# A change to a kernel

A Trainium2 kernel in raw Bass. Each change is traced through the code before it is run; then its result is given, and at the end why.

## The inputs

From the reference program:

~~~python
kernel_name = 'mk_flamingo_gated_d2_seqx_r4_4f5c08'
~~~

The reference program's inputs, by name, type and shape:

~~~text
x: float32 [8, 100, 256]
ctx_1024: float32 [8, 361, 256]
g_xattn: float32 [2]
g_ffn: float32 [2]
L0_xattn_w_ref: float32 [256, 512]
L0_xattn_b_ref: float32 [512]
L0_xattn_w_attn: float32 [256, 768]
L0_xattn_b_attn: float32 [768]
L0_xattn_w_proj: float32 [256, 256]
L0_xattn_b_proj: float32 [256]
L0_ffn_clip_x: float32 [1]
L0_ffn_clip_down: float32 [1]
L0_ffn_w_gate: float32 [704, 256]
L0_ffn_w_up: float32 [704, 256]
L0_ffn_w_down: float32 [256, 704]
L1_xattn_w_q: float32 [256, 256]
L1_xattn_b_q: float32 [256]
L1_xattn_w_k: float32 [256, 256]
L1_xattn_b_k: float32 [256]
L1_xattn_w_v: float32 [256, 256]
L1_xattn_b_v: float32 [256]
L1_xattn_w_o: float32 [256, 256]
L1_xattn_b_o: float32 [256]
L1_ffn_gate_w: float32 [256, 8]
L1_ffn_gate_b: float32 [8]
L1_ffn_w1: float32 [8, 256, 1024]
L1_ffn_b1: float32 [8, 1024]
L1_ffn_w2: float32 [8, 1024, 256]
L1_ffn_b2: float32 [8, 256]
~~~

## The kernel

This version passes the check below. Parts that the changes do not touch are left out, as marked.

~~~python
from contextlib import ExitStack
import concourse.bass as bass
from concourse import mybir
ALU = mybir.AluOpType
ACT = mybir.ActivationFunctionType
F32 = mybir.dt.float32
F16 = mybir.dt.float16
X = mybir.AxisListType.X
XY = mybir.AxisListType.XY
P = 128
WS = 16.0
MAGIC = 12582912.0
# ... lines 13 to 15 left out
def flamingo(nc, x, ctx_seq, g_xattn, g_ffn,
# ... lines 17 to 20 left out
    B, T, D = x.shape
    TC = ctx_seq.shape[1]
    NT = B * T
    H = 16
    DH = D // H
    KC = D // P
    NTILE = -(-NT // P)
    LAST = NT - (NTILE - 1) * P
    FULL = NTILE - 1
    S0 = T + TC
    NI = w_gate.shape[0]
    NIB = -(-NI // P)
    LASTI = NI - (NIB - 1) * P
    E = w1.shape[0]
    DF = w1.shape[2]
    FC = DF // P
    CH = -(-TC // 3)
    CSZ = [CH, (TC - CH) // 2, (TC - CH) // 2]
    COFF = [0, CSZ[0], CSZ[0] + CSZ[1]]
    KROWS = 4 * DH
    SCALE = DH ** -0.5 / (WS * WS)
    CTX_BIAS = -2.0
    VW = DH + 1
    HM = H // 2
    HG = 4
    GW = HG * VW
    VS = GW + VW
    WIDE0 = 512
    TT = [(t * P, P if t < FULL else LAST) for t in range(NTILE)]
    xf = x.rearrange("b t d -> (b t) d")
    of = out.rearrange("b t d -> (b t) d")
    q_dram = nc.dram_tensor("q_scratch", (H, DH, 4, NT), F16, kind="Internal").ap()
    sk_dram = nc.dram_tensor("own_key_scratch", (H, DH, 4, NT), F16, kind="Internal").ap()
    k_dram = [nc.dram_tensor(f"k{l}_scratch", (B, H, DH, 4, TC), F16, kind="Internal").ap() for l in range(2)]
    v1_dram = nc.dram_tensor("v1_scratch", (B, CH, 3 * H * VW), F32, kind="Internal").ap()
    top = ExitStack()
    with top:
        def sb(name, shape, dt=F32, es=top):
            return es.enter_context(nc.sbuf_tensor(name, shape, dt))
        def sem(name):
            return top.enter_context(nc.semaphore(name))
        PS = top.enter_context(nc.psum_tensor("PS", [P, 8, 512], F32))
# ... lines 63 to 69 stand in the diff
        xTh = sb("xTh", [P, KC, NT], F16)
        xTl = sb("xTl", [P, KC, NT], F16)
        ident = sb("ident", [P, P])
        ones = sb("ones", [P, P])
        stats = sb("stats", [P, NTILE, 6])
        mv = sb("mv", [P, NTILE, 2])
        veps = sb("veps", [P, NTILE])
        rstd = sb("rstd", [P, NTILE])
        mhalf = sb("mhalf", [P, NTILE])
        gts = sb("gts", [P, 4])
        tg = sb("tg", [P, 4])
        tgs = sb("tgs", [P, 4])
        clips = sb("clips", [P, 2])
        clipt = sb("clipt", [P, 2])
        bcol = sb("bcol", [P, 5, 2])
        brow = sb("brow", [P, 3, D])
        bpr = sb("bpr", [P, 2, D])
        gbr = sb("gbr", [P, E])
        b1c = sb("b1c", [P, E, FC])
        b2r = sb("b2r", [E, D])
        gwr = sb("gwr", [P, KC, E])
        gwh = sb("gwh", [P, KC, E], F16)
        gwl = sb("gwl", [P, KC, E], F16)
        wph = sb("wph", [P, 2, KC, D], F16)
        wpl = sb("wpl", [P, 2, KC, D], F16)
        w1kh = sb("w1kh", [P, 2, KC, D], F16)
        w1kl = sb("w1kl", [P, 2, KC, D], F16)
        aTh = sb("aTh", [P, KC, NT], F16)
        aTl = sb("aTl", [P, KC, NT], F16)
        magic = sb("magic", [P, 2])
        small = sb("small", [P, 8])
        row1 = sb("row1", [1, 1])
        s_x = sem("x_loaded")
        s_pad = sem("padding_cleared")
        s_bias = sem("biases_loaded")
        s_small = sem("small_inputs_loaded")
        s_biasp = sem("biases_scaled")
        s_wr = [sem(f"raw_weights_loaded{k}") for k in range(4)]
        s_const = sem("constants_made")
# ... lines 109 to 126 left out
        s_exp = sem("exponentials_done")
# ... lines 128 to 130 left out
        s_ev = sem("outcome_copied")
        s_tvd = sem("outcome_turned")
        s_rd = sem("denominators_inverted")
        s_nrm = sem("heads_normalised")
# ... lines 135 to 142 left out
        def split3(pe, out_ap, lh, ll, rh, rl, first, last):
            nc.tensor.matmul(out_ap, lh, rh, start=first, stop=False)
# ... lines 145 to 174 left out
                    last = split3(pe, wide[n % 4][:, t0:t1], wh[:, kc, mb * P:(mb + 1) * P],
                                  wl[:, kc, mb * P:(mb + 1) * P], xTh[:, kc, t0:t1], xTl[:, kc, t0:t1],
                                  kc == 0, kc == KC - 1)
            last.then_inc(s_wd, 1)
        def wide_hi(act, n, dst, bias=None):
            act.wait_ge(s_wd, n + 1)
            src = wide[n % 4][:, 0:NT]
            if bias is None:
                nc.scalar.activation(dst, src, ACT.Copy).then_inc(s_wh, 1)
            else:
                nc.scalar.activation(dst, src, ACT.Identity, bias=bias).then_inc(s_wh, 1)
        def wide_lo(dve, n, hi, dst, bias=None, nh=None):
            dve.wait_ge(s_wh, (n if nh is None else nh) + 1)
            src = wide[n % 4][:, 0:NT]
            if bias is None:
                nc.vector.tensor_tensor(dst, src, hi, ALU.subtract).then_inc(s_wf, 1)
            else:
                nc.vector.scalar_tensor_tensor(out=dst, in0=src, scalar=bias, in1=hi, op0=ALU.add,
                                               op1=ALU.subtract).then_inc(s_wf, 1)
        step = [0]
        def dve_bias_in(dve, l):
            nc.vector.tensor_scalar(bpr[:, l, :], bpr[:, l, :], tg[:, l:l + 1], None, ALU.mult).then_inc(s_dve, 1)
            step[0] += 1
            dve.wait_ge(s_dve, step[0])
            nc.vector.tensor_tensor(xr[:, :, :], xr[:, :, :], bpr[:, l:l + 1, :].to_broadcast([P, NTILE, D]),
                                    ALU.add).then_inc(s_dve, 1)
            step[0] += 1
            dve.wait_ge(s_dve, step[0])
        es_att = top.enter_context(ExitStack())
        bigid = sb("bigid", [T, T], F16, es_att)
        maskv = sb("maskv", [T, 2 * T], F16, es_att)
        KSa = sb("KS", [P, 2, H, S0], F16, es_att)
        KS = [KSa[0:KROWS + 1, p] for p in range(2)]
        QS = [sb(f"QS{p}", [KROWS + 1, H, T], F16, es_att) for p in range(2)]
        PT = sb("PT", [P, 4, H, T], F32, es_att)
        qh = sb("qh", [P, KC, NT], F16, es_att)
        ql = sb("ql", [P, KC, NT], F16, es_att)
        aallw = sb("aall", [P, B, D], F32, es_att)
        aall = aallw[0:T]
        mx = [sb(f"mx{p}", [T, H], F32, es_att) for p in range(2)]
        nm = [sb(f"nm{p}", [H, T], F16, es_att) for p in range(2)]
        rden = sb("rden", [T, H], F32, es_att)
        pvs = sb("pvs", [GW, H // HG * T], F32, es_att)
        Vc = [sb(f"Vc{p}", [CH, 3, H, VS], F32, es_att) for p in range(2)]
        RD = max(NI, 2 * TC)
        share = sb("share", [P, 2 * NIB * D + KC * RD], F32, es_att)
        rg, ru = (share[:, m * NIB * D:(m + 1) * NIB * D].rearrange("p (i d) -> p i d", i=NIB) for m in range(2))
        rd_ = share[:, 2 * NIB * D:].rearrange("p (k n) -> p k n", k=KC)
        cn = [rg[0:CH, 3 * p:3 * p + 3, :] for p in range(2)]
        kc_ = [[r[:, :, :].rearrange("p a d -> p (a d)")[:, p * 2 * TC:(p + 1) * 2 * TC].bitcast(F16).rearrange(
            "p (s k t) -> p s k t", s=2, k=KC) for p in range(2)] for r in (ru, rd_)]
        kfree = KSa[:, 0, :, :].rearrange("p h s -> p (h s)")
        wgT, wuT = (kfree[:, m * KC * NI:(m + 1) * KC * NI].rearrange("p (k i) -> p k i", k=KC) for m in range(2))
        wdT = kfree[:, 2 * KC * NI:2 * KC * NI + NIB * D].rearrange("p (i d) -> p i d", i=NIB)
        wm = sb("wm", [P, 2 * NIB + KC], F32, es_att)
        winv = sb("winv", [P, 2 * NIB + KC], F32, es_att)
        WPIECES = ([(m, kc, ibs) for m in range(2) for kc in range(KC) for ibs in ((0, 1, 2, 3), (4, 5))]
                   + [(2, 0, ibs) for ibs in ((0, 1), (2, 3), (4, 5))])
        s_fw = sem("block_weights_loaded")
        s_fm = sem("block_weight_maxima_taken")
        s_fs = sem("block_weight_scales_made")
        s_fq = sem("block_weights_rounded")
        s_ft = sem("block_weights_turned")
        s_fc = sem("block_weights_in_fp16")
        es_a = es_att.enter_context(ExitStack())
        cTh = [sb(f"cTh{p}", [P, KC, TC], F16, es_a) for p in range(2)]
        cTl = [sb(f"cTl{p}", [P, KC, TC], F16, es_a) for p in range(2)]
        V1s = [xn[0:CH, :, :].rearrange("p t d -> p (t d)")[:, p * 3 * H * VW:(p + 1) * 3 * H * VW].rearrange(
            "p (c h v) -> p c h v", c=3, h=H) for p in range(2)]
        skh, skl = aTh, aTl
        Vs = sb("Vs", [T, B, H, VW], F32, es_a)
        wah = sb("wah", [P, KC, 3 * D], F16, es_a)
        wal = sb("wal", [P, KC, 3 * D], F16, es_a)
        wrh = sb("wrh", [P, KC, D], F16, es_a)
        wrl = sb("wrl", [P, KC, D], F16, es_a)
        wvh = sb("wvh", [P, KC, 2, D], F16, es_a)
        wvl = sb("wvl", [P, KC, 2, D], F16, es_a)
        PTf = PT[:, :, :, :].rearrange("p c h t -> p c (h t)")
        r_attn = PTf[:, 0, 0:KC * 3 * D].rearrange("p (k n) -> p k n", k=KC)
        r_ref = PTf[:, 1, 0:KC * 2 * D].rearrange("p (k n) -> p k n", k=KC)
        r_proj = PTf[:, 1, KC * 2 * D:KC * 3 * D].rearrange("p (k n) -> p k n", k=KC)
        r_l1 = [PTf[:, 2, m * KC * D:(m + 1) * KC * D].rearrange("p (k n) -> p k n", k=KC) for m in range(3)]
        r_l1.append(PTf[:, 3, 0:KC * D].rearrange("p (k n) -> p k n", k=KC))
        krow = PTf[0:H, 3, KC * D:KC * D + S0 // 2 + 1].bitcast(F16)[:, 0:S0]
        MBANK = [2, 0, 1, 2, 0, 1, 2, 0, 1, 0]
        UT, UK, UN, UV = 0, 2, 6, 7
# ... lines 261 to 263 left out
        def pe_T(pe, j, o, kc, n):
# ... lines 265 to 267 left out
            if not (isinstance(n, int) and n < 2):
                pe.wait_ge(s_mf, n - 1)
            bank = misc[MBANK[UT + kc]]
            for c in range(3):
                last = nc.tensor.transpose(bank[:, COFF[c]:COFF[c] + CSZ[c]],
                                           cn[p][0:CSZ[c], c, kc * P:(kc + 1) * P], ident[0:CSZ[c], 0:CSZ[c]])
            last.then_inc(s_md, 1)
        def pe_K(pe, j, o, k, n, nT):
# ... lines 276 to 278 left out
            bank = misc[MBANK[UK + k]][:, 0:TC]
            if k > 1:
                pe.wait_ge(s_mf, n - 1)
            for kc in range(KC):
                last = split3(pe, bank, wh[:, kc, mb * P:(mb + 1) * P], wl[:, kc, mb * P:(mb + 1) * P],
                              cTh[p][:, kc, :], cTl[p][:, kc, :], kc == 0, kc == KC - 1)
            last.then_inc(s_md, 1)
        def pe_V(pe, j, o, c, n):
            p = o % 2
            pe.wait_ge(s_mf, n - 1)
            bank = misc[MBANK[UV + c]][0:CSZ[c], :]
            sl = slice(COFF[c], COFF[c] + CSZ[c])
            for kc in range(KC):
                last = split3(pe, bank, cTh[p][:, kc, sl], cTl[p][:, kc, sl],
                              wvh[:, kc, :, :].rearrange("p l n -> p (l n)"),
                              wvl[:, kc, :, :].rearrange("p l n -> p (l n)"), kc == 0, kc == KC - 1)
            last.then_inc(s_md, 1)
        def pe_SM(pe, j, o, h, layer, smn):
            p = o % 2
            if h % HM == 0:
                nd = NDS[layer]
                pe.wait_ge(s_ks[p][h // HM], 16 * nd * (j + o // 2 + 1) + KSB[layer])
            idx = 2 * H * j + H * o + h + smn
            if not (isinstance(idx, int) and idx < 2):
                pe.wait_ge(s_smf, idx - 1)
            bank = sm_bank[h % 2]
            if layer == 0:
                nc.tensor.matmul(bank[0:T, 0:S0], QS[p][0:KROWS, h, :], KS[p][0:KROWS, h, :],
                                 start=True, stop=False)
                nc.tensor.matmul(bank[0:T, 0:2 * T], bigid[:, :], maskv[:, :], start=False, stop=True
                                 ).then_inc(s_smd, 1)
            else:
                nc.tensor.matmul(bank[0:T, 0:TC], QS[p][0:KROWS, h, :], KS[p][0:KROWS, h, 0:TC],
                                 start=True, stop=True).then_inc(s_smd, 1)
        def pe_N(pe, j, o, smn, n, freed):
            p = o % 2
            pe.wait_ge(s_smf, 2 * H * j + H * (o + 1) + smn)
            pe.wait_ge(s_mf, freed)
            nc.tensor.transpose(misc[MBANK[UN]][0:H, 0:T], mx[p][:, :], ident[0:T, 0:T]).then_inc(s_md, 1)
        def pe_ST(pe, j, o, t, layer, stn, nmc):
            p = o % 2
            nch = 4 - layer
# ... lines 321 to 329 stand in the diff
            else:
                k0, kn = COFF[c], CSZ[c]
            for i in range(HG):
                h = g * HG + i
                last = nc.tensor.matmul(bank[0:kn, i * T:(i + 1) * T], KS[p][:, h, k0:k0 + kn],
                                        QS[p][:, h, :], start=True, stop=True)
            last.then_inc(s_std, 1)
        def pe_PV(pe, j, o, h, layer, stn, mkn, nrn):
            p = o % 2
            nch = 4 - layer
            g = h // HG
            if h % HG == 0:
                per = (H // HG) * nch
                pe.wait_ge(s_exp, 2 * per * j + per * o + nch * (g + 1) + stn)
                if layer == 0:
                    pe.wait_ge(s_msk, 2 * (H // HG) * j + (H // HG) * o + g + 1)
# ... lines 346 to 355 stand in the diff
                    v = VSB[p][:, :, :] if c == 0 else Vc[p][0:kn, c - 1, :, :]
                else:
                    kn = CSZ[c]
                    v = Vc[p][0:kn, c, :, :]
                w0 = g * HG * VS + i * GW
                last = nc.tensor.matmul(dst, v.rearrange("p h v -> p (h v)")[:, w0:w0 + GW], PT[0:kn, c, h, :],
# ... lines 362 to 370 stand in the diff
            act.wait_ge(s_md, n + 1)
            nc.scalar.activation(cTh[o % 2][:, kc, :], misc[MBANK[UT + kc]][:, 0:TC], ACT.Copy).then_inc(s_mh, 1)
        def act_hi_K(act, j, o, k, n):
            p, l, mb = o % 2, k // 2, k % 2
            if o >= 2 and mb == 0:
                act.wait_ge(s_kw[l][p], KW * (j + o // 2))
            act.wait_ge(s_md, n + 1)
            nc.scalar.activation(kc_[l][p][:, 0, mb, :], misc[MBANK[UK + k]][:, 0:TC], ACT.Identity,
                                 bias=bcol[:, 2 + l, mb:mb + 1]).then_inc(s_mh, 1)
        def act_exp(act, j, o, t, layer, stn):
            nch = 4 - layer
            g, c = t // nch, t % nch
            idx = 2 * (H // HG) * nch * j + (H // HG) * nch * o + t + stn
            act.wait_ge(s_std, idx + 1)
            if layer == 0:
                kn, bias = (T, 0.0) if c == 0 else (CSZ[c - 1], ctxb[0:CSZ[c - 1], 0:1])
            else:
                kn, bias = CSZ[c], 0.0
            nc.scalar.activation(PT[0:kn, c, g * HG:(g + 1) * HG, :].rearrange("p h t -> p (h t)"),
                                 st_bank[t % 2][0:kn, 0:HG * T], ACT.Exp, scale=SCALE, bias=bias
# ... lines 391 to 397 stand in the diff
            nc.vector.tensor_tensor(cTl[p][:, kc, :], misc[MBANK[UT + kc]][:, 0:TC], cTh[p][:, kc, :],
                                    ALU.subtract).then_inc(s_mf, 1)
        def dve_lo_K(dve, j, o, k, n, nh):
            p, l, mb = o % 2, k // 2, k % 2
            dve.wait_ge(s_mh, nh + 1)
            nc.vector.scalar_tensor_tensor(out=kc_[l][p][:, 1, mb, :], in0=misc[MBANK[UK + k]][:, 0:TC],
                                           scalar=bcol[:, 2 + l, mb:mb + 1], in1=kc_[l][p][:, 0, mb, :],
                                           op0=ALU.add, op1=ALU.subtract).then_inc(s_mf, 1)
        def dve_V(dve, j, o, c, n):
            p = o % 2
            dve.wait_ge(s_md, n + 1)
            kn = CSZ[c]
            bank = misc[MBANK[UV + c]][0:kn, :].rearrange("p (l h d) -> p l h d", l=2, h=H)
            row = brow[0:kn, 1:3, :].rearrange("p l (h d) -> p l h d", h=H)
            nc.vector.tensor_tensor(Vc[p][0:kn, c, :, 0:DH], bank[:, 0], row[:, 0], ALU.add)
            nc.vector.tensor_tensor(V1s[p][0:kn, c, :, 0:DH], bank[:, 1], row[:, 1], ALU.add).then_inc(s_mf, 1)
        def dve_max(dve, j, o, h, layer, smn):
            p = o % 2
            dve.wait_ge(s_smd, 2 * H * j + H * o + h + smn + 1)
            nc.vector.tensor_reduce(mx[p][:, h:h + 1], sm_bank[h % 2][0:T, 0:(S0 if layer == 0 else TC)], X,
                                    ALU.max).then_inc(s_smf, 1)
        def dve_N(dve, j, o, n):
            p = o % 2
            dve.wait_ge(s_md, n + 1)
            nc.vector.tensor_scalar(nm[p][:, :], misc[MBANK[UN]][0:H, 0:T], -1.0 / (WS * WS), None,
# ... lines 423 to 429 stand in the diff
                                    pv[:, :, 0:DH], rden[:, :].unsqueeze(2).to_broadcast([T, H, DH]),
                                    ALU.mult).then_inc(s_nrm, 1)
        NDS = [3, 2]
        KSB = [0, 16 * 3 * (B // 2)]
        QSLOTS, KSLOTS = ((0, 2, 1), (2, 4, 1)), ((0, 3, 2), (1, 4, 2))
        VSB = [sb(f"VSB{p}", [T, H, VS], F32, es_a) for p in range(2)]
        ctxb = sb("ctxb", [P, 1], F32, es_a)
        s_vsb = [sem(f"own_values_staged{p}") for p in range(2)]
        KW = 16 * 2 * KC
        def sp_ctx(sp, j, o):
            p = o % 2
            b = 2 * j + o
            src = ctx_seq[bass.ds(b, 1), :, :].rearrange("a t d -> (a t) d")
            sp.dma_start(cn[p][:, 0, :], src[0:CH, :]).then_inc(s_ctx[p], 16)
            sp.dma_start(cn[p][0:CSZ[1], 1:3, :], src[CH:TC, :].rearrange("(c t) d -> t c d", c=2)
                         ).then_inc(s_ctx[p], 16)
        def sp_halves_out(sp, dram, halves, mb, slots, sem_):
            for src, (s0, s1, step_) in zip(halves, slots):
                sp.dma_start(dram[mb * HM:(mb + 1) * HM, :, s0:s1:step_, :].rearrange("h d s t -> (h d) s t"),
                             src[:, mb:mb + 1, :].to_broadcast([P, 2, NT])).then_inc(sem_, 16)
        def sp_keys_out(sp, j, o, l):
            p = o % 2
            for mb in range(KC):
                for s in (0, 2):
                    sp.dma_start(k_dram[l][bass.ds(2 * j + o, 1), mb * HM:(mb + 1) * HM, :, s:s + 2, :].rearrange(
                        "b h d s t -> (b h d) s t"), kc_[l][p][:, :, mb, :]).then_inc(s_kw[l][p], 16)
        def sp_stack_in(sp, j, o, mb, dst, dram, own):
            p = o % 2
            hs = slice(mb * HM, (mb + 1) * HM)
            b = 2 * j + o
            if own:
                src = dram[hs, :, :, bass.ds(b * T, T)].rearrange("h d s t -> (d s) h t")
            else:
                src = dram[bass.ds(b, 1), hs].rearrange("b h d s t -> (d s) (b h) t")
            sp.dma_start(dst, src).then_inc(s_ks[p][mb], 16)
        def sp_stack0(sp, j, o, mb):
            p, hs = o % 2, slice(mb * HM, (mb + 1) * HM)
            sp_stack_in(sp, j, o, mb, QS[p][0:KROWS, hs, :], q_dram, True)
            sp_stack_in(sp, j, o, mb, KS[p][0:KROWS, hs, 0:T], sk_dram, True)
# ... lines 469 to 475 left out
        with nc.Block() as block:
            @block.sync
            def _(sp):
# ... lines 479 to 509 left out
                sp.dma_start(VSB[0][:, :, 0:VW], Vs[:, 0, :, :]).then_inc(s_vsb[0], 16)
# ... lines 511 to 519 left out
                def round0(j, u, ctx, keys, nxt):
# ... lines 521 to 523 left out
                    if nxt:
                        sp.wait_ge(s_std, 16 * (2 * j + u) + 8)
                        sp.dma_start(VSB[1 - p][:, :, 0:VW], Vs[:, bass.ds(2 * j + u + 1, 1), :, :].rearrange(
# ... lines 527 to 547 left out
                with sp.Fori(0, B // 2 - 2) as j:
                    for u in range(2):
                        round0(j, u, True, True, True)
                for u in range(2):
                    round0(B // 2 - 2, u, False, True, True)
                for p in range(2):
                    for l in range(2):
                        sp.wait_ge(s_kw[l][p], KW * B // 2)
                FI = (NIB - 1) * P
                for dst, src in ((rg, w_gate), (ru, w_up)):
                    sp.dma_start(dst[:, 0:NIB - 1, :], src[0:FI, :].rearrange("(i p) d -> p i d", p=P)).then_inc(s_fw, 16)
                    sp.dma_start(dst[0:LASTI, NIB - 1, :], src[FI:NI, :]).then_inc(s_fw, 16)
                sp.dma_start(rd_[:, :, 0:NI], w_down.rearrange("(k p) n -> p k n", p=P)).then_inc(s_fw, 16)
                round0(B // 2 - 1, 0, False, False, True)
                for p in range(2):
                    sp.wait_ge(s_v1w[p], 16 * B // 2)
            @block.gpsimd
            def _(pool):
# ... lines 566 to 590 left out
                def masks(j, u):
                    for g in range(H // HG):
                        hs = slice(g * HG, (g + 1) * HG)
                        pool.wait_ge(s_exp, 16 * (2 * j + u) + 4 * g + 2)
                        pool.sem_inc(s_mb, 1)
                        nc.gpsimd.affine_select(out=PT[0:T, 0, hs, :], in_=PT[0:T, 0, hs, :], compare_op=ALU.is_ge,
                                                fill=0.0, base=0, pattern=[[0, HG], [1, T]], channel_multiplier=-1)
                        nc.gpsimd.affine_select(out=PT[0:T, 1, hs, :], in_=PT[0:T, 1, hs, :],
                                                compare_op=ALU.not_equal, fill=0.0, base=0,
                                                pattern=[[0, HG], [-1, T]], channel_multiplier=1).then_inc(s_msk, 1)
                with pool.Fori(0, B // 2 - 1) as j:
                    for u in range(2):
                        masks(j, u)
                masks(B // 2 - 1, 0)
                masks(B // 2 - 1, 1)
            @block.scalar
            def _(act):
                for k, (dst, src) in enumerate((
# ... lines 609 to 616 left out
                    act.dma_start(dst, src, allow_slow_non_contiguous=k <= 4).then_inc(s_bias, 16)
                act.wait_ge(s_wr[0], 16)
                nc.scalar.activation(wah[:, :, :], r_attn, ACT.Copy, scale=WS).then_inc(s_wh8, 1)
                for kc in range(KC):
                    wide_hi(act, kc, xTh[:, kc, :])
                for dst, src in (
# ... lines 623 to 628 left out
                    act.dma_start(dst, src).then_inc(s_small, 16)
# ... lines 630 to 636 left out
                nc.scalar.activation(wrh[:, :, :], r_ref[:, :, 0:D], ACT.Copy, scale=WS)
                nc.scalar.activation(wvh[:, :, 0, :], r_ref[:, :, D:2 * D], ACT.Copy, scale=WS)
                nc.scalar.activation(wph[:, 0, :, :], r_proj, ACT.Copy, scale=WS)
                nc.scalar.activation(gwh[:, :, :], gwr[:, :, :], ACT.Copy, scale=WS).then_inc(s_wh8, 1)
                nc.scalar.activation(tg[:, :], gts[:, :], ACT.Tanh)
                nc.scalar.activation(clipt[:, :], clips[:, :], ACT.Tanh, scale=0.5).then_inc(s_tanh, 1)
                for n, dsts in ((8, (w1kh[:, 0], wvh[:, :, 1])), (9, (w1kh[:, 1], wph[:, 1]))):
                    act.wait_ge(s_wd, n + 1)
                    for i, dst in enumerate(dsts):
                        last = nc.scalar.activation(dst, wide[n % 4][:, 512 * i:512 * i + 512].rearrange(
                            "p (k n) -> p k n", k=KC), ACT.Copy, scale=WS)
# ... lines 648 to 666 left out
                def round0(j, u, keys, weights=False):
# ... lines 668 to 679 left out
                    act_evac(act, j, u, 0)
                with act.Fori(0, B // 2 - 1) as j:
                    for u in range(2):
                        round0(j, u, True)
                for u in range(2):
                    round0(B // 2 - 1, u, False, u == 1)
            @block.tensor
            def _(pe):
# ... lines 688 to 746 left out
                def round0(j, u, keys, nxt, weights=False):
                    n0 = 16 + 10 * (2 * j + u)
                    h = 0
                    for t in range(16):
# ... lines 751 to 759 left out
                        if nxt:
                            for _ in range(SMH[t]):
                                pe_SM(pe, j, u + 1, h, 0, 0)
                                h += 1
                        if t >= 4:
                            pe_PV(pe, j, u, t - 4, 0, 0, 0, 0)
# ... lines 766 to 770 left out
                    for i in range(4):
                        pe_PV(pe, j, u, 12 + i, 0, 0, 0, 0)
# ... lines 773 to 780 left out
                    pe_turn(pe, j, u, 0)
                with pe.Fori(0, B // 2 - 1) as j:
                    for u in range(2):
                        round0(j, u, True, True)
                round0(B // 2 - 1, 0, False, True)
                round0(B // 2 - 1, 1, False, False, True)
            @block.vector
            def _(dve):
# ... lines 789 to 804 left out
                for p in range(2):
                    nc.vector.memset(V1s[p][:, :, :, DH:VW], WS)
                nc.vector.memset(Vs[:, :, :, DH:VW], WS)
                dve.wait_ge(s_wh8, 2)
                for dst, src, hi in ((wrl[:, :, :], r_ref[:, :, 0:D], wrh[:, :, :]),
# ... lines 810 to 812 left out
                    last = nc.vector.scalar_tensor_tensor(out=dst, in0=src, scalar=WS, in1=hi, op0=ALU.mult,
# ... lines 814 to 832 left out
                for p in range(2):
                    nc.vector.memset(Vc[p][:, :, :, DH:VW], WS)
# ... lines 835 to 848 left out
                def round0(j, u, keys, nxt):
# ... lines 850 to 853 left out
                    for t in range(16):
                        if keys and t in TKS:
                            k = TKS[t]
                            if k == 2 and not (isinstance(j, int) and i < 2):
# ... lines 858 to 862 left out
                        if nxt:
                            for _ in range(SMH[t]):
# ... lines 865 to 873 left out
                with dve.Fori(0, B // 2 - 1) as j:
                    for u in range(2):
                        round0(j, u, True, True)
                round0(B // 2 - 1, 0, False, True)
# ... lines 878 to 892 left out
                for k, (m, kc, ibs) in enumerate(WPIECES):
# ... lines 894 to 898 left out
                    elif ibs[-1] < NIB - 1:
# ... lines 900 to 906 left out
                round0(B // 2 - 1, 1, False, False)
# ... lines 908 to 918 left out
        def pe_attT(pe, kc, name):
            pe_free(pe, name)
            for b in range(B):
# ... lines 922 to 924 left out
        def act_attT(act, kc, name):
            act.wait_ge(s_wd, U[name] + 1)
            src = W(name).rearrange("p (a n) -> p a n", a=2)[:, :, 0:4 * T]
            nc.scalar.activation(aTh[:, kc, :].rearrange("p (a n) -> p a n", a=2), src, ACT.Copy).then_inc(s_wh, 1)
# ... lines 929 to 976 left out
        es_f = es_att.enter_context(ExitStack())
# ... lines 978 to 990 left out
        with nc.Block() as block:
            @block.gpsimd
            def _(pool):
                pool_rstd(pool, 1)
            @block.scalar
            def _(act):
# ... lines 997 to 1012 left out
            def _(pe):
# ... lines 1014 to 1052 left out
            def _(dve):
# ... lines 1054 to 1096 left out
                    link(nc.vector.tensor_reduce(hmx[0:n, ib:ib + 1], hid[0:n, ib, :], X, ALU.max,
                                                 apply_absolute_value=True))
                nc.vector.tensor_reduce(small[:, 2:3], hmx[:, :], X, ALU.max).then_inc(s_am, 1)
                dve_max_bcast(dve, "hm", "hb", clipt[:, 1:2], 6)
                for ib in range(NIB):
                    n = P if ib < NIB - 1 else LASTI
                    link(nc.vector.tensor_scalar(hid[0:n, ib, :], hid[0:n, ib, :], small[0:n, 7:8], MAGIC,
                                                 ALU.mult, ALU.add))
                    nc.vector.tensor_scalar(hid[0:n, ib, :], hid[0:n, ib, :], MAGIC + QMAX, MAGIC - QMAX - 1.0,
                                            ALU.min, ALU.max).then_inc(s_hq, 1)
                link(nc.vector.tensor_scalar(sdb[:, :], sdb[:, :], small[:, 6:7], tg[:, 2:3], ALU.mult, ALU.mult))
                for name, rows, t0, t1 in tile_groups("y0", "y1"):
                    dve.wait_ge(s_wd, U[name] + 1)
                    o0 = (t0 % 4) * D
                    ins = nc.vector.tensor_tensor(
                        xn[0:rows, t0:t1, :], W(name)[0:rows, o0:o0 + (t1 - t0) * D].rearrange("p (t d) -> p t d", d=D),
                        sdb[0:rows, :].unsqueeze(1).to_broadcast([rows, t1 - t0, D]), ALU.mult)
                    if t1 in (4, NTILE):
                        ins.then_inc(s_wf, 1)
                        dve.wait_ge(s_wf, U[name] + 1)
                    else:
                        link(ins)
                    link(nc.vector.tensor_tensor(xr[0:rows, t0:t1, :], xr[0:rows, t0:t1, :], xn[0:rows, t0:t1, :],
                                                 ALU.add))
        es_f.close()
        es_m = es_att.enter_context(ExitStack())
        w1r = share[:, 0:KC * DF].rearrange("p (k n) -> p k n", k=KC)
        w2r = share[:, KC * DF:KC * DF + FC * D].rearrange("p (f n) -> p f n", f=FC)
        w1h = [sb(f"w1h{p}", [P, KC, FC, P], F16, es_m) for p in range(2)]
        w1l = [sb(f"w1l{p}", [P, KC, FC, P], F16, es_m) for p in range(2)]
        w2h = [sb(f"w2h{p}", [P, FC, D], F16, es_m) for p in range(2)]
        w2l = [sb(f"w2l{p}", [P, FC, D], F16, es_m) for p in range(2)]
        s_w1 = sem("expert_w1_loaded")
        s_w2 = sem("expert_w2_loaded")
        s_w1h = sem("expert_w1_high_half")
        s_w2h = sem("expert_w2_high_half")
        s_w1l = sem("expert_w1_split")
        s_w2l = sem("expert_w2_split")
        SMN, STN, NBN = H * B, 16 * B, B
# ... lines 1136 to 1142 stand in the diff
            sp.dma_start(w1r[:, :, :], w1[bass.ds(e, 1)].rearrange("e (k p) n -> p (e k) n", p=P)).then_inc(s_w1, 16)
        def sp_w2(sp, e):
            sp.dma_start(w2r[:, :, :], w2[bass.ds(e, 1)].rearrange("e (p f) n -> p (e f) n", f=FC)).then_inc(s_w2, 16)
        def act_w1(act, e, p):
            act.wait_ge(s_w1, 16 * (e + 1))
            nc.scalar.activation(w1h[p][:, :, :, :], w1r[:, :, :].rearrange("p k (m c) -> p k c m", c=FC), ACT.Copy,
                                 scale=WS).then_inc(s_w1h, 1)
        def act_w2(act, e, p):
            act.wait_ge(s_w2, 16 * (e + 1))
            nc.scalar.activation(w2h[p][:, :, :].rearrange("p c n -> p (c n)"), w2r[:, :, :].rearrange("p c n -> p (c n)"),
                                 ACT.Copy, scale=WS).then_inc(s_w2h, 1)
        def dve_w1(dve, e, p):
            dve.wait_ge(s_w1h, e + 1)
            for k in range(KC):
                last = nc.vector.scalar_tensor_tensor(
                    out=w1l[p][:, k, :, :], in0=w1r[:, k, :].rearrange("p (m c) -> p c m", c=FC), scalar=WS,
                    in1=w1h[p][:, k, :, :], op0=ALU.mult, op1=ALU.subtract)
            last.then_inc(s_w1l, 1)
        def dve_w2(dve, e, p):
            dve.wait_ge(s_w2h, e + 1)
            nc.vector.scalar_tensor_tensor(out=w2l[p][:, :, :].rearrange("p c n -> p (c n)"),
                                           in0=w2r[:, :, :].rearrange("p c n -> p (c n)"), scalar=WS,
                                           in1=w2h[p][:, :, :].rearrange("p c n -> p (c n)"), op0=ALU.mult,
                                           op1=ALU.subtract).then_inc(s_w2l, 1)
        with nc.Block() as block:
            @block.sync
            def _(sp):
                for o in range(2):
                    for mb in range(KC):
                        sp_stack1(sp, 0, o, mb, queries=False)
                sp_w1(sp, 0)
                sp_w2(sp, 0)
                sp.dma_start(Vc[0][:, :, :, 0:VW].rearrange("p c h v -> p (c h) v"),
                             v1_dram[0].rearrange("p (n v) -> p n v", v=VW)).then_inc(s_vc[0], 16)
                for mb in range(KC):
                    sp.wait_ge(s_wf, U[f"q{mb}"] + 1)
                    sp_halves_out(sp, q_dram, (qh, ql), mb, QSLOTS, s_qw)
                sp.wait_ge(s_qw, QB + 16 * 4)
                for o in range(2):
                    for mb in range(KC):
                        sp_stack1(sp, 0, o, mb, keys=False)
                sp.wait_ge(s_mf, MN + 1)
                sp.dma_start(QS[0][KROWS:KROWS + 1, :, :], nm[0][:, :]).then_inc(s_nm[0], 16)
                sp.wait_ge(s_w1l, 1)
                sp_w1(sp, 1)
                def round1(j, u, keys, nxt):
                    p = u % 2
                    i = 2 * j + u
                    if nxt:
                        sp.wait_ge(s_std, STN + NST1 * i + 6)
                        sp.dma_start(Vc[1 - p][:, :, :, 0:VW].rearrange("p c h v -> p (c h) v"),
                                     v1_dram[bass.ds(i + 1, 1)].rearrange("b p (n v) -> (b p) n v", v=VW)
                                     ).then_inc(s_vc[1 - p], 16)
                    if keys:
                        sp_stack1(sp, j, u + 2, 0)
                    if nxt:
                        sp.wait_ge(s_mf, MN + i + 2)
                        sp.dma_start(QS[1 - p][KROWS:KROWS + 1, :, :], nm[1 - p][:, :]).then_inc(s_nm[1 - p], 16)
                    if keys:
                        sp.wait_ge(s_std, STN + NST1 * (i + 1))
                        sp_stack1(sp, j, u + 2, 1)
                with sp.Fori(0, B // 2 - 1) as j:
                    for u in range(2):
                        round1(j, u, True, True)
                round1(B // 2 - 1, 0, False, True)
            @block.gpsimd
            def _(pool):
                pool_rstd(pool, 2)
            @block.scalar
            def _(act):
                for kc in range(KC):
                    wide_hi(act, U[f"q_x{kc}"], xTh[:, kc, :])
                for mb in range(KC):
                    wide_hi(act, U[f"q{mb}"], qh[:, mb, :], bcol[:, 4, mb:mb + 1])
                act_w1(act, 0, 0)
                act_w2(act, 0, 0)
# ... lines 1219 to 1230 stand in the diff
                for kc in range(KC):
                    pe_free(pe, f"q_x{kc}")
                    transpose_rows(pe, U[f"q_x{kc}"], kc, 2)
                pe.wait_ge(s_wf, U["q_x1"] + 1)
                for mb in range(KC):
                    pe_free(pe, f"q{mb}")
                    project_T(pe, U[f"q{mb}"], w1kh[:, 1], w1kl[:, 1], mb)
                pe.wait_ge(s_wf, U["q1"] + 1)
                for h in range(H):
                    pe_SM(pe, 0, 0, h, 1, SMN)
                pe_N(pe, 0, 0, SMN, MN, MN)
# ... lines 1242 to 1251 stand in the diff
                                h += 1
                            if t == NSTEP1:
                                pe_N(pe, j, o + 1, SMN, MN + i + 1, MN + i + 1)
# ... lines 1255 to 1268 stand in the diff
                layernorm_stats(dve)
                layernorm_rows(dve, 2)
                for kc in range(KC):
                    wide_lo(dve, U[f"q_x{kc}"], xTh[:, kc, :], xTl[:, kc, :], None, UH[f"q_x{kc}"])
                for mb in range(KC):
                    wide_lo(dve, U[f"q{mb}"], qh[:, mb, :], ql[:, mb, :], bcol[:, 4, mb:mb + 1], UH[f"q{mb}"])
                nc.vector.memset(KS[0][KROWS:KROWS + 1, :, 0:TC], WS * WS)
                for h in range(H):
                    dve_max(dve, 0, 0, h, 1, SMN)
                dve_N(dve, 0, 0, MN)
                dve_w1(dve, 0, 0)
                dve_w2(dve, 0, 0)
                def round1(j, o, first, nxt):
                    i = 2 * j + o
# ... lines 1283 to 1289 stand in the diff
                round1(0, 0, True, True)
                with dve.Fori(0, B // 2 - 1) as j:
                    for o in (1, 2):
                        round1(j, o, False, True)
                round1(B // 2 - 1, 1, False, False)
                dve_norm(dve, B // 2 - 1, 1, NBN)
                dve_w1(dve, 1, 1)
        lg = sb("lg", [P, NTILE, E])
        sc = sb("sc", [P, NTILE, E])
        rk = sb("rk", [P, NTILE, E])
        red = sb("red", [P, NTILE])
        cmp_ = sb("cmp", [P, NTILE, E, E])
        eqq = sb("eqq", [P, NTILE, E, E])
        low = sb("low", [P, E, E])
        cs = sb("cs", [P, NTILE, E])
        cT = xn[0:E, :, :].rearrange("p t d -> p (t d)")[:, 0:NT]
        hA = PTf.rearrange("p c n -> p (c n)").bitcast(F16)
        hB = KSa[:, :, :, :].rearrange("p a h s -> p (a h s)")
        hTh, hTl = ([h_[:, k * FC * NT:(k + 1) * FC * NT].rearrange("p (f n) -> p f n", f=FC) for h_ in (hA, hB)]
                    for k in range(2))
        af = aallw[:, :, :].rearrange("p b d -> p (b d)")
        rr = [af[:, 0:NT], af[:, NT:2 * NT], qh[:, :, :].rearrange("p k n -> p (k n)").bitcast(F32)]
        YR = 4
        YB = 3
        s_ex = sem("logits_through_exp")
        s_lg = sem("logits_ready")
        s_low = sem("order_mask_made")
        s_cb = sem("router_done")
        s_hd = sem("hidden_product_done")
        s_r = sem("hidden_through_relu")
        s_hh = sem("hidden_high_half")
        s_hl = sem("hidden_split")
        s_yd = sem("expert_product_done")
        s_ya = sem("expert_product_added")
        s_acc = sem("residual_ready")
        with nc.Block() as block:
            @block.sync
            def _(sp):
                def round_w(e, first, second):
                    if first:
# ... lines 1330 to 1343 left out
            def _(pool):
# ... lines 1345 to 1359 left out
            def _(act):
# ... lines 1361 to 1366 left out
                def highs(e, q):
                    for f in range(FC):
                        act.wait_ge(s_r, FC * e + f + 1)
                        nc.scalar.activation(hTh[q][:, f, :], rr[f % 3][:, :], ACT.Copy).then_inc(s_hh, 1)
# ... lines 1371 to 1379 left out
            def _(pe):
# ... lines 1381 to 1408 left out
                def hidden(e, q):
                    pe.wait_ge(s_w1l, e + 1)
                    for f in range(FC):
                        n = FC * e + f
                        if not (isinstance(n, int) and n < 2):
# ... lines 1414 to 1422 left out
                def outcome(e, q):
                    pe.wait_ge(s_hl, FC * (e + 1))
                    pe.wait_ge(s_w2l, e + 1)
                    for t, (t0, tn) in enumerate(TT):
                        n = NTILE * e + t
                        pe.wait_ge(s_ya, n - (YR if t >= YR else NTILE - YR) + 1 + YB)
                        bank = PS[0:tn, 4 + t % YR, 0:D]
                        for f in range(FC):
                            last = split3(pe, bank, hTh[q][:, f, t0:t0 + tn], hTl[q][:, f, t0:t0 + tn],
# ... lines 1432 to 1442 left out
            def _(dve):
# ... lines 1444 to 1491 left out
                def relus(e, q):
                    for f in range(FC):
                        n = FC * e + f
                        dve.wait_ge(s_hd, n + 1)
                        if not (isinstance(n, int) and n < 3):
# ... lines 1497 to 1499 left out
                def adds(e, q, nw1, nw2):
                    for t, (t0, tn) in enumerate(TT):
# ... lines 1502 to 1507 left out
                        nc.vector.scalar_tensor_tensor(out=xr[0:tn, t, :], in0=PS[0:tn, 4 + t % YR, 0:D],
# ... lines 1509 to 1539 left out
~~~

## The check

Each version is built for the chip and then run in the instruction-level simulator with its race detector on. The run must end, and the outputs must be finite and agree with the reference within bounds. A version can fail by a data race, a semaphore race, a deadlock, NaN or inf, wrong values, a read of memory that it has not written, or a refusal by the build. The simulator fills memory that was never written with NaN and refuses most reads of bytes that still belong to an earlier tile. The race detector takes semaphore waits and drains, with what follows from them, as order. Queue order serves between TensorE's matmuls and transposes, except in the row-tile case below; on another engine it does not order a compute instruction's write after an earlier compute instruction's read, whatever the distance. It also counts as data races, when nothing orders them, two engines on one PSUM bank and 32-partition quadrant, reads included; two matmuls from different row tiles of one tiling mode into one bank and quadrant; and two Pool instructions in which different Q7 cores both read or both write the same 16 partitions, the cores being counted from each operand's start partition. A wait on an engine's compute instruction covers its earlier compute instructions. Most reads of SBUF or PSUM bytes last written under another tensor's name are refused, padding included.

## Change 1, to the kernel above

~~~diff
--- before.py
+++ after.py
@@ -63,7 +63,7 @@
         wide = [PS[:, 2 * w:2 * w + 2, :].rearrange("p a n -> p (a n)") for w in range(4)]
         sm_bank = [PS[:, 0, :], PS[:, 1, :]]
         st_bank = [PS[:, 2, :], PS[:, 3, :]]
-        pv_bank = PS[:, 4, :]
+        pv_bank = [PS[:, 4, :], PS[:, 5, :]]
         misc = [PS[:, 5, :], PS[:, 6, :], PS[:, 7, :]]
         xr = sb("xr", [P, NTILE, D])
         xn = sb("xn", [P, NTILE, D])
@@ -321,9 +321,8 @@
             g, c = t // nch, t % nch
             if t == 0:
                 pe.wait_ge(s_nm[p], 16 * (j + o // 2 + 1) + nmc)
-            if t >= 2:
-                idx = 2 * (H // HG) * nch * j + (H // HG) * nch * o + t + stn
-                pe.wait_ge(s_exp, idx - 1)
+            if t >= 2 or layer == 1:
+                pe.wait_ge(s_exp, 2 * (H // HG) * nch * j + (H // HG) * nch * o + t + stn - 1)
             bank = st_bank[t % 2]
             if layer == 0:
                 k0, kn = (0, T) if c == 0 else (T + COFF[c - 1], CSZ[c - 1])
@@ -346,10 +345,12 @@
                 else:
                     if g == 0:
                         pe.wait_ge(s_vc[p], 16 * (j + o // 2 + 1))
-            if h == 0 and (isinstance(j, int) or layer == 1) and not (isinstance(j, int) and 2 * j + o + nrn == 0):
+            if h == 0 and layer == 1:
+                pe.wait_ge(s_nrm, 2 * j + o + nrn - 1)
+            elif h == 0 and isinstance(j, int) and 2 * j + o > 0:
                 pe.wait_ge(s_nrm, 2 * j + o + nrn)
             i = h % HG
-            dst = pv_bank[0:GW, g * T:(g + 1) * T]
+            dst = pv_bank[p * layer][0:GW, g * T:(g + 1) * T]
             for c in range(nch):
                 if layer == 0:
                     kn = T if c == 0 else CSZ[c - 1]
@@ -362,9 +363,10 @@
                                         start=(i == 0 and c == 0), stop=(i == HG - 1 and c == nch - 1))
             last.then_inc(s_pvd, 1)
         def pe_turn(pe, j, o, bsum):
+            bank = pv_bank[o % 2 if bsum else 0]
             pe.wait_ge(s_ev, 2 * j + o + 1 + bsum)
             for g in range(H // HG):
-                last = nc.tensor.transpose(pv_bank[0:T, g * GW:(g + 1) * GW], pvs[:, g * T:(g + 1) * T],
+                last = nc.tensor.transpose(bank[0:T, g * GW:(g + 1) * GW], pvs[:, g * T:(g + 1) * T],
                                            ident[0:GW, 0:GW])
             last.then_inc(s_tvd, 1)
         def act_hi_T(act, j, o, kc, n):
@@ -391,7 +393,8 @@
                                  ).then_inc(s_exp, 1)
         def act_evac(act, j, o, bsum):
             act.wait_ge(s_pvd, H * (2 * j + o + 1 + bsum))
-            nc.scalar.activation(pvs[:, :], pv_bank[0:GW, 0:H // HG * T], ACT.Copy).then_inc(s_ev, 1)
+            bank = pv_bank[o % 2 if bsum else 0]
+            nc.scalar.activation(pvs[:, :], bank[0:GW, 0:H // HG * T], ACT.Copy).then_inc(s_ev, 1)
         def dve_lo_T(dve, j, o, kc, n, nh):
             p = o % 2
             dve.wait_ge(s_mh, nh + 1)
@@ -423,7 +426,7 @@
                                     ALU.mult).then_inc(s_mf, 1)
         def dve_norm(dve, j, o, bsum):
             dve.wait_ge(s_tvd, 2 * j + o + 1 + bsum)
-            pv = pv_bank[0:T, 0:H * VW].rearrange("p (h v) -> p h v", h=H)
+            pv = pv_bank[o % 2 if bsum else 0][0:T, 0:H * VW].rearrange("p (h v) -> p h v", h=H)
             nc.vector.reciprocal(rden[:, :], pv[:, :, DH]).then_inc(s_rd, 1)
             dve.wait_ge(s_rd, 2 * j + o + 1 + bsum)
             nc.vector.tensor_tensor(aall[:, bass.ds(2 * j + o, 1), :].rearrange("p a (h d) -> p (a h) d", h=H),
@@ -1136,7 +1139,9 @@
         MN = 80
         SMH1 = [2, 2, 2, 1, 2, 1, 2, 1, 2, 1, 0, 0]
         NSTEP1 = 11
-        PVH1 = [0, 0, 0, 2, 1, 1, 2, 1, 1, 2, 1, 1]
+        PVL1 = [2, 1, 1, 0, 0, 0, 0, 0, 0, 0, 0, 0]
+        PVH1 = [0, 0, 0, 1, 2, 1, 1, 2, 1, 1, 2, 1]
+        NTURN1 = 4
         NST1 = 12
         QB = 16 * 8
         def sp_w1(sp, e):
@@ -1219,12 +1224,14 @@
                 def round1(j, o, first):
                     for t in range(NST1):
                         act_exp(act, j, o, t, 1, STN)
-                    act_evac(act, j, o, NBN)
+                        if t == NTURN1 - 1 and not first:
+                            act_evac(act, j, o - 1, NBN)
                 round1(0, 0, True)
                 with act.Fori(0, B // 2 - 1) as j:
                     for o in (1, 2):
                         round1(j, o, False)
                 round1(B // 2 - 1, 1, False)
+                act_evac(act, B // 2 - 1, 1, NBN)
                 act_w1(act, 1, 1)
             @block.tensor
             def _(pe):
@@ -1242,10 +1249,15 @@
                 def round1(j, o, first, nxt):
                     i = 2 * j + o
                     h = hv = 0
+                    hl = sum(PVH1)
                     for t in range(NST1):
                         pe_ST(pe, j, o, t, 1, STN, 16 * (B // 2))
-                        if t == 1 and not first:
-                            pe_turn(pe, j, o - 1, NBN)
+                        if not first:
+                            for _ in range(PVL1[t]):
+                                pe_PV(pe, j, o - 1, hl, 1, STN, 0, NBN)
+                                hl += 1
+                            if t == NTURN1:
+                                pe_turn(pe, j, o - 1, NBN)
                         if nxt:
                             for _ in range(SMH1[t]):
                                 pe_SM(pe, j, o + 1, h, 1, SMN)
@@ -1255,14 +1267,13 @@
                         for _ in range(PVH1[t]):
                             pe_PV(pe, j, o, hv, 1, STN, 0, NBN)
                             hv += 1
-                    for _ in range(H - hv):
-                        pe_PV(pe, j, o, hv, 1, STN, 0, NBN)
-                        hv += 1
                 round1(0, 0, True, True)
                 with pe.Fori(0, B // 2 - 1) as j:
                     for o in (1, 2):
                         round1(j, o, False, True)
                 round1(B // 2 - 1, 1, False, False)
+                for h in range(sum(PVH1), H):
+                    pe_PV(pe, B // 2 - 1, 1, h, 1, STN, 0, NBN)
                 pe_turn(pe, B // 2 - 1, 1, NBN)
             @block.vector
             def _(dve):
@@ -1283,7 +1294,7 @@
                     for h in range(H):
                         if nxt:
                             dve_max(dve, j, o + 1, h, 1, SMN)
-                        if h == 1 and not first:
+                        if h == 7 and not first:
                             dve_norm(dve, j, o - 1, NBN)
                     if nxt:
                         dve_N(dve, j, o + 1, MN + i + 1)
~~~

### Trace

1. The hunks in order.
- a. `pv_bank` becomes a list, PSUM banks 4 and 5. `misc` stays banks 5, 6, 7, so `pv_bank[1]` is `misc[0]`.
- b. `pe_ST`: the `s_exp` wait now also runs at t = 0, 1 in layer 1.
- c. `pe_PV`: in layer 1 at h = 0 the `s_nrm` wait drops by one; `dst` is `pv_bank[p * layer]`.
- d, e, f. `pe_turn`, `act_evac`, `dve_norm` take bank `o % 2 if bsum else 0`.
- g. New `PVL1`, `PVH1`, `NTURN1 = 4`.
- h. ACT: evacuation of round o-1 moves after exp t = 3 of round o; a final `act_evac` is added.
- i. PE: late PV heads of round o-1 at t = 0..2, turn at t = 4; tail PV loop moved after the last round.
- j. DVE: `dve_norm(o-1)` moves from h = 1 to h = 7.

2. Counts. Round index i = 2j+o; STN = 16B, NBN = B, NST1 = 12 (nch = 3, four groups). `PVH1` sums to 1+2+1+1+2+1+1+2+1 = 12, `PVL1` to 4, so heads 12..15 are late. On-time heads: h0 at t3, h1-2 at t4, h3 at t5, h4 at t6, h5-6 at t7, h7 at t8, h8 at t9, h9-10 at t10, h11 at t11. Group g waits `s_exp` >= STN+12i+3(g+1): h0 needs exps 0..2, h4 exps 0..5, h8 exps 0..8, each with its score matmul already issued. `s_pvd` still grows by 16 a round. With o = 1, 2 in the loop, o-1 is 0, 1, and p = (o-1) % 2 matches the parity of i-1.

3. Layer 0. `p * layer` = 0 and `bsum` = 0 select bank 4; the `elif` is the old condition for layer 0 with nrn = 0. Unchanged.

4. Is bank 5 shared with a `misc[0]` user in layer 1? `MBANK[UN]` = `MBANK[6]` = 2, so `pe_N` and `dve_N` use `misc[2]`, bank 7. The T, K, V units use `misc[0]` but appear only in layer 0. `wide[2]` covers banks 4 and 5; all q projections are consumed by `pe.wait_ge(s_wf, U["q1"] + 1)` before any PV, and each `wide_lo` follows its `wide_hi`. The first write to bank 5 is round 1 at t3, well after that wait. No sharing in this block.

5. Reuse of a PV bank. Round i writes bank i % 2 at h0 after `s_nrm` >= i+B-1, which is the norm of round i-2, the last reader of that bank. Round 0 waits B-1, met already; layer 0 ended in an earlier block. Round 2 waits B+1, the norm of round 0. The late heads of i-1 go to the other bank, columns 3T..4T, group 3 opening with `start` at h12; groups 0..2 there are complete, and the Trainium skill, PSUM, states that `first_mm` clears bits, not data. Round i's groups accumulate in a different bank, so no group loses its bits. `act_evac(i-1)` waits `s_pvd` >= 16(i+B), all heads; `pe_turn` waits `s_ev`; `dve_norm` waits `s_tvd`. The chain per bank is closed.

6. `pvs`. Evac(i) overwrites what turn(i-1) read. Turn(i-1) is issued at round i, t4; evac(i) waits for head 15 of round i, issued at round i+1, t2, and a wait on a PE instruction covers earlier ones. Ordered.

7. `PT`: can exps of round i overwrite what late PV heads still read? Late heads read `PT[:, c, 12..15, :]`. Exp t of round i writes group t // 3; group 3 is t = 9..11 and waits `s_std` for ST(t), issued after the late PVs at t0..2. Group 0 (t = 0..2) was read by heads 0..3 of round i-1, before ST(0). Late h12 waits `s_exp` >= STN+12(i-1)+12, all exps of i-1. Closed by `act.wait_ge(s_std, idx + 1)`.

8. `st_bank`. The removed tail loop carried the h12 wait on all exps before the next ST(0). Now ST(0) waits idx-1 = STN+12i-1, meaning exp 10 of round i-1, which read bank 2; ST(1) waits exp 11, bank 3. Round 0 waits STN-1 and STN, both met. Hunk b replaces the lost order.

9. `Vc`. The sync queue in round i runs `sp.wait_ge(s_std, STN + NST1 * i + 6)` and loads `Vc[1 - p]` for round i+1, the buffer that round i-1 reads. The late reads come at t0..2 of round i; the count means ST(5) of round i is done, issued later on PE. For i = 0 there is no earlier reader in this block. Round 1 late-reads `Vc[0]`, and round 2's load waits STN+18. Covered. The `s_vc` wait sits at g = 0 only, so late heads add none.

10. `KS`, `QS`, `nm`. These are read by `pe_SM` and `pe_ST`, whose order is unchanged; PV does not touch them. `sp_stack1` is left out of the listing.

11. Deadlock? ACT: exps 0..3, then evac(i-1) waits for h15, issued after ST(2); PE reaches it needing exps up to 0 (ST(2) waits idx-1) and all exps of i-1. ST(4) waits for exp 2, ST(5) for exp 3; turn at t4 waits evac, which needs exp 3 done on ACT, which needs ST(3), issued. PV h0 at t3 waits exp 2 and norm(i-2).
DVE round i: maxes for i+1, h0..7, then norm(i-1). SMH1 issues h0-1, h2-3, h4-5, h6 at t0..3, h7-8 at t4 after the turn. Max h7 needs SM h7, which follows turn(i-1); norm(i-1) needs that turn. SM h waits max h-2, SM h9 at t5 needs max h7, SM h10 needs max h8, after norm(i-1), whose turn is issued. Norm(i-2) ran in DVE round i-1, needing only PE round i-1. No cycle.

12. Last round (i = B-1, nxt false). DVE runs norm(B-2) at h7, then norm(B-1). PE: late heads of B-2, own head h0, turn, own heads h1..11, tail heads 12..15 with o = 1 into bank 5, then `pe_turn` waits `s_ev` >= 2B. ACT: evac(B-2) gives 2B-1, the added evac gives 2B. In round 0 `first` skips evac, turn and late heads on all engines. Totals match the old B evacuations.

13. `rden`. Reciprocal(i) rewrites what norm(i-1)'s multiply read, same engine. It waits `s_tvd` for turn(i), issued at round i+1, t4, after PV h0 of round i+1 at t3, which waited `s_nrm` >= i+B, norm(i-1). For i = B-1 there is no round i+1: turn(B-1) follows PV h0 of round B-1, which waited only norm(B-3).

14. That last case needs following. Norm(B-2)'s multiply reads `rden`; the next DVE instruction, with no maxes or `dve_N` between, is reciprocal(B-1), writing `rden`, after waiting `s_tvd` >= 2B. Turn(B-1) derives from evac(B-1), from the tail PVs; PE's last `s_nrm` wait is (B-1)+B-1 = 2B-2, while norm(B-2) raises it to 2B-1. PE's waits on DVE in the last round: no `pe_SM`, no `pe_N`. `s_nm` derives from `dve_N` of DVE round B-2, before norm(B-2). ACT waits only on PE. `s_vc` for round B-1 comes from an `s_std` wait. Before the change h0 of round B-1 waited 2B-1, which covered this read. Now no wait orders the write after the read, and the check's rule gives no queue order for that on DVE.

15. Weighing. Banks, `PT`, `Vc`, `pvs` and counts close; no cycle appears. One write-after-read on `rden` between the last two `dve_norm` calls has lost its semaphore order, independent of schedule. The run should reach that point and the detector should report a data race.

Verdict before the run: it fails with a data race (chance of passing: 10 in 100).

### Result

The version failed with a data race.

~~~text
RaceCondition: Single-core race (core 0)
WRITE(rden) without proper synchronization with prior op READ(rden) which is DVE instruction #589, but this WRITE is only synchronized with DVE instructions through #588.
Prior Instruction I-4713 : DVE TensorTensor wait:S[denominators_inverted]>=15 out=[dt.float32@aall_set+1536:[[2048, 100], [1, 256]]] in=[dt.float32@PS_set+2048:[[4096, 100], [17, 16], [1, 16]], dt.float32@rden_set:[[16, 100], [1, 16], [0, 16]]] op=AluOpType.mult  update:S[heads_normalised]++1
Current Instruction I-4715 : DVE Reciprocal wait:S[outcome_turned]>=16 out=[dt.float32@rden_set:[[16, 100], [1, 16]]] in=[dt.float32@PS_set+2576:[[4096, 100], [17, 16]]]  update:S[denominators_inverted]++1
~~~

## Trying a fix

Step 14 found this fault. Instruction #589, I-4713, is the multiply of norm(B-2), which brings `s_nrm` to 15, or 2B-1 with B = 8. I-4715 is the last reciprocal: even with its `outcome_turned` wait at 16 it is synchronized with DVE only through #588. The write of `rden` needs that missing count.

~~~diff
--- before.py
+++ after.py
@@ -1304,4 +1304,5 @@
                         round1(j, o, False, True)
                 round1(B // 2 - 1, 1, False, False)
+                dve.wait_ge(s_nrm, 2 * B - 1)
                 dve_norm(dve, B // 2 - 1, 1, NBN)
                 dve_w1(dve, 1, 1)
~~~

The wait is met by the increment of norm(B-2), already issued on DVE, so it cannot deadlock, and it orders the last write of `rden` after the reported read. The only later increment follows the wait. Earlier layer 1 rounds keep their order through head 0 of the next round. The remaining risk is a second race hidden behind this one, in `pvs`, `PT` or the two banks; the recount of the trace finds none. Chance of passing: 90 in 100.

The patched version passed the check.

The passing run confirms that the missing order on `rden` was the only fault the check found in the change; the patched version was not run on a chip. The wait cures the fault and keeps both PV banks, the late heads and the moved turn. It gives up only the freedom of the last reciprocal to start before the preceding multiply is complete. Hunk b was not tested alone.

## Why change 1 failed

The rule comes from the check: on VectorE, queue order does not order a write after an earlier read. Before the change, the `s_nrm` wait at h = 0 in `pe_PV` covered the preceding norm, and `s_pvd`, `s_ev` and `s_tvd` carried that order to the reciprocal. Whether a chip would give wrong values here is unsettled: the run shows only the missing order. The stale results that the Trainium skill, VectorE: DVE Perf Modes, reports between two VectorE instructions with no semaphore are of the opposite kind, a read after a write.

The trace in hindsight. Step 14 decided it, after step 13 isolated the last round; both hold.

Step 4 rested on left-out lines for `project_T`, and step 10 named `sp_stack1` as left out. Step 10 is false in one detail: `pe_SM` and `pe_ST` do not read `nm`. The sync queue copies `nm` into the last row of `QS`, which `pe_ST` reads after its `s_nm` wait; the change touches neither the copy nor that wait. The patched version adds only one wait before the last `dve_norm` and passes, so the bank, `PT`, `Vc`, `pvs` and deadlock questions of steps 4 to 12 close for the simulator.

To carry over. When a change lowers a semaphore wait by one round to deepen a pipeline, list every single-buffered tile that the old wait ordered through other engines, a same-engine write after a read included. Trace the last round separately, since no following round supplies the order there.
